# A change to a kernel

A Trainium2 kernel in raw Bass. Each change is traced through the code before it is run; then its result is given, and at the end why.

## The inputs

From the reference program:

~~~python
kernel_name = 'mk_adaln_ffn_d2_seqx_r4_f29fa9'
~~~

The reference program's inputs, by name, type and shape:

~~~text
x: float32 [8, 256, 1024]
condB_thresholds: float32 [8]
condB_deltas: float32 [8]
condB_zeropoints: float32 [8]
itok_B_0_2: int32 [8]
L0_ffn_router_w: float32 [4, 1024]
L0_ffn_A: float32 [4, 16, 1024]
L0_ffn_B: float32 [4, 1024, 16]
L1_cond_W: float32 [1024, 1024]
L1_cond_lora_A: float32 [5, 1024, 32]
L1_cond_lora_B_w: float32 [1024, 32]
L1_ffn_gate: float32 [8, 16]
L1_ffn_kernel: float32 [1024, 1024]
L1_ffn_bias: float32 [1024]
L1_ffn_lora_A: float32 [16, 32, 1024]
L1_ffn_lora_B: float32 [16, 1024, 32]
L1_ffn_lora_A_shared: float32 [32, 1024]
L1_ffn_lora_B_shared: float32 [1024, 32]
~~~

## The kernel

This version passes the check below.

~~~python
import numpy as np
import concourse.bass as bass
from concourse import mybir
F32 = mybir.dt.float32
F32R = mybir.dt.float32r
I16 = mybir.dt.int16
I32 = mybir.dt.int32
U8 = mybir.dt.uint8
ALU = mybir.AluOpType
ACT = mybir.ActivationFunctionType
AX = mybir.AxisListType.X
P = 128
BATCH = 8
TOK = 256
TT = TOK // P
D = 1024
KT = D // P
G = 8
E, R0 = 4, 16
ER = E * R0
RT = ER + E
R = 32
NL = 16
RG = P // NL
NG = R // RG
LAB = 5
HALF = D // 2
HALVES = 2
STEPS = HALVES * KT
BG = P // R
LEVELS = 63.0
TOP_K = 2.0
ZSLOTS = 4
KPARTS = 4
WARM, WARMUPS = 256, 9
LORA0 = 4.0
LORA1 = 0.5
def build(nc, a, out_t, itok):
    arena = [(nc.sbuf_base + 31) // 32 * 32]
    def place(name, shape, dt, at=None, after=0):
        size = int(np.prod(shape[1:])) * mybir.dt.size(dt)
        size = (size + 31) // 32 * 32
        if at is None:
            at = arena[0]
            arena[0] += size
        t = nc.alloc_sbuf_tensor_at(name, shape, dt, offset=at + after)
        return t[:], at
    p_hi, _ = place("p_hi", [P, HALVES, KT, HALF], F32R)
    p_lo, p_lo_at = place("p_lo", [P, HALVES, KT, HALF], F32R)
    p_hi_at = p_lo_at - HALVES * KT * HALF * 4
    half_bytes = KT * HALF * 4
    val, _ = place("val", [P, 4, KT, TOK], F32)
    absx, _ = place("absx", [P, KT, TOK], F32)
    level, _ = place("level", [P, 2, KT, TOK], I16)
    inside, _ = place("inside", [P, 2, KT, TOK], U8)
    xq, _ = place("xq", [P, 2, KT, TOK], F32)
    xs, xs_at = place("xs", [P, KT, TOK], F32)
    ost, ost_at = place("ost", [P, TT, D], F32)
    x_hi, x_hi_at = place("x_hi", [P, 2, KT, TOK], F32R)
    x_lo, x_lo_at = place("x_lo", [P, 2, KT, TOK], F32R)
    ub, ub_at = place("ub", [P, 2, KT, 2 * R], F32)
    tb, tb_at = place("tb", [P, 2, D], F32)
    ust, _ = place("ust", [P, 2, BATCH * R], F32)
    ab, ab_at = place("ab", [3 * R, 2, D], F32R)
    ab_raw, _ = place("ab_raw", [3 * R, 2, D], F32, x_lo_at)
    ra, _ = place("ra", [P, KT, RT], F32)
    bet, bet_at = place("bet", [P, KT, 2 * ER], F32)
    mg, _ = place("mg", [P, TT, 2 * ER], F32)
    zt, zt_at = place("zt", [P, ZSLOTS, TOK], F32)
    ident, _ = place("ident", [P, P], F32R)
    ones, _ = place("ones", [P, P], F32R)
    small, _ = place("small", [P, 3 * G + BATCH + RG], F32)
    par = small[:, 0:3 * G].rearrange("p (a g) -> p a g", a=3)
    gate_rep, gsel = small[:, 3 * G:3 * G + BATCH], small[:, 3 * G + BATCH:]
    thr, _ = place("thr", [P, G], F32)
    inv, _ = place("inv", [P, G], F32)
    shift, _ = place("shift", [P, G], F32)
    unshift, _ = place("unshift", [P, G], F32)
    width, _ = place("width", [P, G], F32)
    before, _ = place("before", [P, TT, E, E], F32)
    lg, _ = place("lg", [P, TT, E], F32)
    beats, _ = place("beats", [P, TT, E, E], F32)
    ties, _ = place("ties", [P, TT, E, E], F32)
    rank, _ = place("rank", [P, TT, E], F32)
    best, _ = place("best", [P, TT], F32)
    gap, _ = place("gap", [P, TT, E], F32)
    expo, _ = place("expo", [P, TT, E], F32)
    gates, _ = place("gates", [P, TT, E], F32)
    total, _ = place("total", [P, TT], F32)
    itok_sb, _ = place("itok_sb", [1, BATCH], I32)
    gmix, _ = place("gmix", [P, RG, BATCH], F32)
    la, _ = place("la", [P, NG, D], F32, p_hi_at)
    lb, _ = place("lb", [P, NG, D], F32, p_lo_at)
    kst, _ = place("kst", [P, KT, HALF], F32, p_hi_at, half_bytes)
    aefft, _ = place("aefft", [P, KT, BATCH * R], F32, p_lo_at, half_bytes)
    alt, _ = place("alt", [P, BATCH // BG, D], F32, p_lo_at, half_bytes + KT * BATCH * R * 4)
    kp_hi, _ = place("kp_hi", [P, KT, HALF], F32R, x_hi_at)
    kp_lo, _ = place("kp_lo", [P, KT, HALF], F32R, x_lo_at)
    bias_raw, _ = place("bias_raw", [P, D], F32, ab_at)
    bias, _ = place("bias", [P, D], F32R, ab_at, D * 4)
    w_bytes = KT * P * 4
    w_hi = [place(f"w_hi{i}", [P, KT, P], F32R, xs_at, 2 * i * w_bytes)[0] for i in range(2)]
    w_lo = [place(f"w_lo{i}", [P, KT, P], F32R, xs_at, (2 * i + 1) * w_bytes)[0] for i in range(2)]
    wst = [place(f"wst{i}", [P, KT, P], F32, at)[0] for i, at in enumerate((ub_at, bet_at))]
    ident_raw, _ = place("ident_raw", [P, P], F32, zt_at)
    tst, _ = place("tst", [P, 2, D], F32, tb_at)
    warm, _ = place("warm", [P, WARM], F32, tb_at)
    bw, bw_at = place("bw", [P, KT, P], F32)
    bu, _ = place("bu", [P, 2, 2 * R], F32, bw_at)
    cbd, _ = place("cbd", [P, BATCH // BG, P], F32, zt_at, TOK * 4)
    bdmask, _ = place("bdmask", [P, P], F32, zt_at, P * 4)
    bet_hi, _ = place("bet_hi", [P, KT, 2 * ER], F32R, ost_at)
    bet_lo, _ = place("bet_lo", [P, KT, 2 * ER], F32R, ost_at, KT * 2 * ER * 4)
    assert arena[0] <= nc.sbuf_usable_end, (arena[0], nc.sbuf_usable_end)
    t_dram = nc.dram_tensor("t_dram", (R, BATCH, D), F32).ap()
    u_dram = nc.dram_tensor("u_dram", (BATCH, P, KT, R), F32).ap()
    bank = [nc.alloc_psum_tensor(f"bank{i}", [P, HALF], F32)[:] for i in range(8)]
    obank, sbank, cols = bank[0:4], bank[4:6], bank[0:6]
    zbank, midbank = bank[6], bank[7]
    misc, cbank = zbank, midbank
    kring = [[sbank[0], sbank[1], zbank], [zbank, sbank[1]]]
    ubank = sbank[0][:, 0:BATCH * R]
    mgbank = midbank[:, HALF // 2:HALF]
    sem = nc.alloc_semaphore
    consts_in, lb_in, ab_in, bw_in, itok_in, alt_in, ra_in = (
        sem(n) for n in ("consts_in", "lb_in", "ab_in", "bw_in", "itok_in", "alt_in", "ra_in"))
    xq_in = [sem("xq_in0"), sem("xq_in1")]
    k2_in, w_in, bet_in = sem("k2_in"), [sem("w_in0"), sem("w_in1")], sem("bet_in")
    bias_in, x_done = sem("bias_in"), sem("x_done")
    ones_made, bias_hi_made, bias_made, taken = sem("ones_made"), sem("bias_hi_made"), sem("bias_made"), sem("taken")
    lora_in = [sem(f"lora_in{g}") for g in range(NG)]
    small_in, warm_made = sem("small_in"), sem("warm_made")
    k_part_in = [sem(f"k_part_in{i}") for i in range(KPARTS)]
    ab_hi_made, ab_lo_made = sem("ab_hi_made"), sem("ab_lo_made")
    xs_in, z_read = sem("xs_in"), sem("z_read")
    u_stored = [sem("u_stored0"), sem("u_stored1")]
    ub_in = [sem("ub_in0"), sem("ub_in1")]
    tb_in = [sem("tb_in0"), sem("tb_in1")]
    t_stored, v_moved = [sem("t_stored0"), sem("t_stored1")], sem("v_moved")
    out_stored = [sem("out_stored0"), sem("out_stored1")]
    ident_made = sem("ident_made")
    tables, table_step, gmix_made = sem("tables"), sem("table_step"), sem("gmix_made")
    afull, afree, tfull = sem("afull"), sem("afree"), sem("tfull")
    cfull, cbd_made = sem("cfull"), sem("cbd_made")
    vfull, v_made = sem("vfull"), sem("v_made")
    t_made = sem("t_made")
    kfull, k_sum, kp_hi_made, kp_lo_made = sem("kfull"), sem("k_sum"), sem("kp_hi_made"), sem("kp_lo_made")
    w_hi_made, w_lo_made = sem("w_hi_made"), sem("w_lo_made")
    ufull, u_made = sem("ufull"), sem("u_made")
    ofull, p_hi_made, ofree = sem("ofull"), sem("p_hi_made"), sem("ofree")
    abs_made, levels_made, raised = sem("abs_made"), sem("levels_made"), sem("raised")
    valued, masked, merged, q_made = sem("valued"), sem("masked"), sem("merged"), sem("q_made")
    mid_made, gate_step, gap_made, exp_made = sem("mid_made"), sem("gate_step"), sem("gap_made"), sem("exp_made")
    gates_made = sem("gates_made")
    mg_made, mgt_full, mgt_made = sem("mg_made"), sem("mgt_full"), sem("mgt_made")
    x_hi_made, x_lo_made = sem("x_hi_made"), sem("x_lo_made")
    bet_hi_made, bet_lo_made, bpfull, bp_made = sem("bet_hi_made"), sem("bet_lo_made"), sem("bpfull"), sem("bp_made")
    mg_zeroed = sem("mg_zeroed")
    bufull, bu_made = sem("bufull"), sem("bu_made")
    zfull, zt_made = sem("zfull"), sem("zt_made")
    XPARTS = 2
    XK = KT // XPARTS
    RING = len(obank)
    CRING = len(cols)
    N_CONST = 3
    TILES = TT * HALVES
    AHEAD = 5
    LAGS = [(2, 3, 4, 5, 6)] * 2 + [(2, 4, 5, 6, 7)] * (BATCH - 4) + [(1, 2, 3, 4, 5)] * 2
    TAKEN = [1, 1, 2, 1, 2, 2, 1, 1, 2, 1, 0, 1, 0, 1, 1, 1, 1, 1]
    ORDER = [(c, g) for c in range(BATCH) for g in range(G)]
    SLOTS = STEPS + BATCH * KT
    LAST = STEPS + BATCH * KT - 8
    rest, room = len(ORDER) - AHEAD - sum(TAKEN), LAST + 1 - len(TAKEN)
    TAKEN += [(i + 1) * rest // room - i * rest // room for i in range(room)]
    TAKEN += [0] * (SLOTS - len(TAKEN))
    starts = [AHEAD + sum(TAKEN[:i]) for i in range(SLOTS + 1)]
    GROUPS = [ORDER[starts[i]:starts[i + 1]] for i in range(SLOTS)] + [[]]
    DONE = [max([-1] + [i for i in range(SLOTS) if (c, G - 1) in GROUPS[i]]) for c in range(BATCH)]
    MID, RANK, GATE, TURN, OUT = {}, {}, {}, {}, {}
    for c, d in enumerate(DONE):
        mid_at, rank_at, gate_at, turn_at, out_at = LAGS[c]
        MID[d + mid_at], RANK[d + rank_at], GATE[d + gate_at], TURN[d + turn_at] = c, c, c, c
        OUT[d + out_at if c < ZSLOTS else max(d + out_at, STEPS + (c - ZSLOTS + 1) * KT)] = c
    OUT = {c: at for at, c in OUT.items()}
    OUT_AT = OUT
    OUT = {at: c for c, at in OUT_AT.items()}
    XAT, ZAT = (1, 3), 4
    LOADS = STEPS - 2
    def step_of(m):
        return m if m < KT else m + 2
    def load_of(n):
        return n if n < KT else 2 * KT - 1 - n if n < KT + 2 else n - 2
    def tile_of(n):
        return n if n < KT else STEPS - 1 - n
    def side(n):
        return n % 2 if n < KT else (n + 1) % 2
    def former(m):
        return {KT: KT - 1, KT + 1: KT - 2}.get(m, m - 2)
    ZEND = [max(b * KT - 1, OUT_AT[b] - STEPS) for b in range(BATCH)]
    CLOSE = [max(b * KT + 1, ZEND[b] + 1) for b in range(BATCH)]
    LAG = 3
    TAKE = [max(2 * q + 1, CLOSE[q // TILES]) + LAG for q in range(BATCH * TILES)]
    def slot(b, j):
        return STEPS + b * KT + j
    def acc(c):
        return c % 2
    def turn(c, g):
        return acc(c) if g == 0 else 2 + g % 2
    x_v, w_v, k_v = a["xt"], a["w"], a["k"]
    KO = KT // KPARTS
    with nc.allow_non_contiguous_dma(reason="rows of 1 KB and small constants"), nc.Block() as block:
        @block.gpsimd
        def _(pool):
            def quant_input(c):
                if c == 1:
                    pool.wait_ge(lb_in, 16)
                if c >= 2:
                    pool.wait_ge(levels_made, (c - 1) * G)
                    pool.wait_ge(abs_made, c - 1)
                pool.dma_start(xq[:, c % 2], x_v[c]).then_inc(xq_in[c % 2], 16)
            for c in range(BATCH):
                quant_input(c)
        @block.sync
        def _(sp):
            sp.dma_start(small, a["small"]).then_inc(small_in, 16)
            sp.dma_start(ab_raw, a["ab"]).then_inc(ab_in, 16)
            for g in range(NG):
                sp.dma_start(la[:, g], a["la"][:, g]).then_inc(lora_in[g], 16)
            sp.dma_start(bw, a["bw"]).then_inc(bw_in, 16)
            for i in range(KPARTS):
                sp.dma_start(kst[:, i * KO:(i + 1) * KO], k_v[0, :, i * KO:(i + 1) * KO]).then_inc(k_part_in[i], 16)
            for n in range(2):
                sp.dma_start(wst[n], w_v[n]).then_inc(w_in[n], 16)
            sp.dma_start(lb, a["lb"]).then_inc(lb_in, 16)
            for dst, name in ((bdmask, "bdmask"), (ident_raw, "ident"), (before, "before")):
                sp.dma_start(dst, a[name]).then_inc(consts_in, 16)
            sp.dma_start(itok_sb, itok).then_inc(itok_in, 16)
            sp.dma_start(ra, a["ra"]).then_inc(ra_in, 16)
            sp.wait_ge(itok_in, 16)
            label = [sp.value_load(itok_sb[0:1, b:b + 1], min_val=0, max_val=LAB - 1) for b in range(BATCH)]
            for b in range(BATCH):
                sp.dma_start(alt[b % BG * R:(b % BG + 1) * R, b // BG],
                             a["alt"][bass.ds(label[b], 1)].rearrange("o r i -> (o r) i")).then_inc(alt_in, 16)
            sp.wait_ge(kp_hi_made, KT)
            sp.wait_ge(kp_lo_made, KT)
            sp.wait_ge(vfull, 1)
            sp.dma_start(kst, k_v[1]).then_inc(k2_in, 16)
            for g in range(NG):
                sp.wait_ge(t_made, 2 * (g + 1))
                sp.dma_start(t_dram[g * RG:(g + 1) * RG].rearrange("r b d -> (r b) d"), tst[0:2 * R, g % 2]).then_inc(t_stored[g % 2], 16)
            def adapters(b):
                s = b % 2
                sp.dma_start(ub[:, s, :, 0:R], u_dram[b]).then_inc(ub_in[s], 16)
                sp.dma_start(ub[:, s, :, R:2 * R], a["al"][bass.ds(label[b], 1)].rearrange("o p k r -> p (o k) r")).then_inc(ub_in[s], 16)
            def rows(b):
                sp.dma_start(tb[0:R, b % 2], t_dram[:, b]).then_inc(tb_in[b % 2], 16)
            def u_store(i):
                sp.wait_ge(u_made, i + 1)
                sp.dma_start(u_dram[:, :, i].rearrange("b p r -> p b r"), ust[:, i % 2].rearrange("p (b r) -> p b r", b=BATCH)).then_inc(u_stored[i % 2], 16)
            for m in range(2, LOADS):
                n = step_of(m)
                sp.wait_ge(w_hi_made, former(m) + 1)
                sp.wait_ge(w_lo_made, former(m) + 1)
                sp.wait_ge(ufull, min(former(m) + 1, KT))
                sp.dma_start(wst[side(n)], w_v[tile_of(n)]).then_inc(w_in[side(n)], 16)
                if m - 2 < KT:
                    u_store(m - 2)
                if m == KT + 2:
                    for s in range(2):
                        sp.wait_ge(t_stored[s], 16 * NG // 2)
                    sp.wait_ge(kfull, HALVES * KT)
                    sp.wait_ge(v_made, HALVES)
                    for s in range(2):
                        sp.dma_start(tb[R:2 * R, s], tst[3 * R:4 * R, 0]).then_inc(v_moved, 16)
                        rows(s)
                    sp.dma_start(bias_raw, a["bias"]).then_inc(bias_in, 16)
            for s in range(2):
                sp.wait_ge(u_stored[s], 16 * KT // 2)
            sp.wait_ge(w_hi_made, LOADS - 1)
            sp.wait_ge(w_lo_made, LOADS - 1)
            sp.dma_start(bet, a["bet"]).then_inc(bet_in, 16)
            sp.wait_ge(w_hi_made, LOADS)
            sp.wait_ge(w_lo_made, LOADS)
            for b in range(2):
                adapters(b)
            sp.wait_ge(ofull, STEPS)
            sp.dma_start(xs, x_v[0]).then_inc(xs_in, 16)
            def xs_load(b):
                sp.wait_ge(x_lo_made, b * XPARTS)
                sp.wait_ge(z_read, b)
                sp.dma_start(xs, x_v[b]).then_inc(xs_in, 16)
                if b + 1 < BATCH:
                    adapters(b + 1)
            xs_load(1)
            for b in range(BATCH):
                if b + 2 < BATCH:
                    xs_load(b + 2)
                for t in range(TT):
                    sp.wait_ge(taken, b * TILES + (t + 1) * HALVES)
                    sp.dma_start(out_t[b, t], ost[:, t]).then_inc(out_stored[t], 16)
                if b + 2 < BATCH:
                    sp.wait_ge(ofull, STEPS + (b + 1) * TILES)
                    rows(b + 2)
            for t in range(TT):
                sp.wait_ge(out_stored[t], 16 * BATCH)
        @block.scalar
        def _(act):
            def magnitude(c):
                if c:
                    act.wait_ge(q_made, c)
                nc.scalar.activation(absx, xq[:, c % 2], ACT.Abs).then_inc(abs_made, 1)
            def levels(c, g):
                if g == 0:
                    act.wait_ge(xq_in[c % 2], 16 * (c // 2 + 1))
                if c * G + g >= 2:
                    act.wait_ge(raised, c * G + g - 1)
                nc.scalar.activation(level[:, g % 2], xq[:, c % 2], ACT.Copy, scale=inv[:, g:g + 1]).then_inc(levels_made, 1)
            def raise_levels(c, g):
                act.wait_ge(levels_made, c * G + g + 1)
                if g == 0 and c >= 2:
                    act.wait_ge(mid_made, c - 1)
                elif g >= 3:
                    act.wait_ge(merged, c * (G - 1) + g - 2)
                elif c and g:
                    act.wait_ge(merged, c * (G - 1) + 1 - g)
                nc.scalar.activation(val[:, turn(c, g)], level[:, g % 2], ACT.Relu, bias=shift[:, g:g + 1],
                                     scale=par[:, 1, g:g + 1]).then_inc(raised, 1)
            def quant(c, g):
                if g + 1 < G:
                    levels(c, g + 1)
                elif c + 1 < BATCH:
                    levels(c + 1, 0)
                raise_levels(c, g)
                if c and g == 1:
                    magnitude(c)
            def weight_hi(m):
                n = step_of(m)
                act.wait_ge(w_in[side(n)], 16 * (m // 2 + 1))
                if n >= 2:
                    act.wait_ge(ofull, n - 1)
                nc.scalar.activation(w_hi[side(n)], wst[side(n)], ACT.Copy).then_inc(w_hi_made, 1)
            def kp_split(h):
                for o in range(KT):
                    act.wait_ge(k_sum, h * KT + o + 1)
                    if h == 1 and o == 0:
                        act.wait_ge(ofull, KT)
                    nc.scalar.activation(kp_hi[:, o], kst[:, o], ACT.Copy).then_inc(kp_hi_made, 1)
            def v_rows(h):
                act.wait_ge(vfull, h + 1)
                nc.scalar.activation(tst[3 * R:4 * R, 0, h * HALF:(h + 1) * HALF], misc[3 * R:4 * R], ACT.Copy,
                                     scale=LORA1).then_inc(v_made, 1)
            def gate_exp(c):
                act.wait_ge(gap_made, c + 1)
                nc.scalar.activation(expo, gap, ACT.Exp).then_inc(exp_made, 1)
            def gated_out(c):
                act.wait_ge(mgt_full, c + 1)
                if c >= ZSLOTS:
                    act.wait_ge(ofull, STEPS + (c - ZSLOTS + 1) * TILES)
                nc.scalar.activation(zt[2 * R:P, c % ZSLOTS], mgbank[ER:2 * ER, 0:TOK], ACT.Copy).then_inc(mgt_made, 1)
            def x_part(c, p):
                act.wait_ge(xs_in, 16 * (c + 1))
                if c < 2:
                    act.wait_ge(ofull, STEPS)
                else:
                    act.wait_ge(x_done, c - 1)
                part = slice(p * XK, (p + 1) * XK)
                nc.scalar.activation(x_hi[:, c % 2, part], xs[:, part], ACT.Copy).then_inc(x_hi_made, 1)
            def bu_out(c):
                act.wait_ge(bufull, c + 1)
                if c >= 2:
                    act.wait_ge(zfull, c - 1)
                nc.scalar.activation(bu[2 * R:P, c % 2], zbank[ER:2 * ER, TOK:TOK + 2 * R], ACT.Copy).then_inc(bu_made, 1)
            def bp_out(s):
                for h in range(HALVES):
                    act.wait_ge(bpfull, h + 1)
                    act.wait_ge(v_moved, 32)
                    nc.scalar.activation(tb[2 * R:P, s, h * HALF:(h + 1) * HALF], sbank[h][ER:2 * ER], ACT.Copy).then_inc(bp_made, 1)
            def bias_hi():
                act.wait_ge(bias_in, 16)
                nc.scalar.activation(bias, bias_raw, ACT.Copy).then_inc(bias_hi_made, 1)
            def out_tile(n):
                c, (t, h) = n // TILES, divmod(n % TILES, HALVES)
                act.wait_ge(ofull, STEPS + n + 1)
                if c:
                    act.wait_ge(out_stored[t], 16 * c)
                nc.scalar.activation(ost[:, t, h * HALF:(h + 1) * HALF], cols[n % CRING], ACT.Copy).then_inc(taken, 1)
            def rows_out(n):
                g, h = divmod(n, HALVES)
                act.wait_ge(tfull, n + 1)
                if g >= 2 and h == 0:
                    act.wait_ge(t_stored[g % 2], 16 * (g // 2))
                nc.scalar.activation(tst[0:2 * R, g % 2, h * HALF:(h + 1) * HALF], obank[n % RING][0:2 * R],
                                     ACT.Copy).then_inc(t_made, 1)
            act.wait_ge(ab_in, 16)
            nc.scalar.activation(ab, ab_raw, ACT.Copy).then_inc(ab_hi_made, 1)
            act.wait_ge(tables, 1)
            levels(0, 0)
            raise_levels(0, 0)
            levels(0, 1)
            raise_levels(0, 1)
            for m in range(KT // 2):
                act.wait_ge(afull, m + 1)
                for i in range(2):
                    last = nc.scalar.activation(
                        aefft[:, 2 * m + i].rearrange("p (b g r) -> p b g r", b=BATCH, g=NG),
                        obank[m][:, i * BATCH * R:(i + 1) * BATCH * R].rearrange("p (g r b) -> p b g r", g=NG, b=BATCH), ACT.Copy)
                last.then_inc(afree, 1)
            magnitude(0)
            levels(0, 2)
            weight_hi(0)
            kp_split(0)
            quant(*ORDER[2])
            act.wait_ge(consts_in, 16 * N_CONST)
            nc.scalar.activation(ident, ident_raw, ACT.Copy).then_inc(ident_made, 1)
            weight_hi(1)
            quant(*ORDER[3])
            v_rows(0)
            for n in range(NG * HALVES):
                rows_out(n)
                if n == NG - 1:
                    quant(*ORDER[4])
            for c, g in GROUPS[0]:
                quant(c, g)
            def p_out(n):
                act.wait_ge(ofull, n + 1)
                h, i = n // KT, tile_of(n)
                nc.scalar.activation(p_hi[:, h, i], obank[n % RING], ACT.Copy).then_inc(p_hi_made, 1)
            for n in range(STEPS):
                if n == KT:
                    kp_split(1)
                if n and n + 1 < STEPS and n + 1 not in (KT, KT + 1):
                    weight_hi(load_of(n + 1))
                if n < KT:
                    act.wait_ge(ufull, n + 1)
                    if n >= 2:
                        act.wait_ge(u_stored[n % 2], 16 * (n // 2))
                    nc.scalar.activation(ust[:, n % 2], ubank, ACT.Copy).then_inc(u_made, 1)
                if n:
                    p_out(n - 1)
                if n == KT:
                    v_rows(1)
                if n == STEPS - 1:
                    act.wait_ge(ofull, STEPS - 1)
                    act.wait_ge(bet_in, 16)
                    nc.scalar.activation(bet_hi, bet, ACT.Copy).then_inc(bet_hi_made, 1)
                if n in OUT:
                    gated_out(OUT[n])
                if n == STEPS - 2:
                    bias_hi()
                for c, g in GROUPS[n + 1]:
                    quant(c, g)
                if n in RANK:
                    gate_exp(RANK[n])
            p_out(STEPS - 1)
            for p in range(XPARTS):
                x_part(0, p)
            for c, g in GROUPS[STEPS + 1]:
                quant(c, g)
            bp_out(0)
            bu_out(0)
            for q in range(BATCH * KT + LAG + 1):
                b, j = divmod(q, KT)
                if q - 1 in ZEND:
                    z = ZEND.index(q - 1)
                    act.wait_ge(zfull, z + 1)
                    if z >= ZSLOTS:
                        act.wait_ge(ofull, STEPS + (z - ZSLOTS + 1) * TILES)
                    nc.scalar.activation(zt[0:2 * R, z % ZSLOTS], zbank[0:2 * R, 0:TOK], ACT.Copy).then_inc(zt_made, 1)
                if q == 1:
                    bp_out(1)
                for n in range(BATCH * TILES):
                    if TAKE[n] == q:
                        out_tile(n)
                if slot(b, j) in OUT:
                    gated_out(OUT[slot(b, j)])
                if 0 < q < BATCH * KT:
                    for c, g in GROUPS[slot(b, j) + 1]:
                        quant(c, g)
                if slot(b, j) in RANK:
                    gate_exp(RANK[slot(b, j)])
                if b + 1 < BATCH and j in XAT:
                    x_part(b + 1, XAT.index(j))
                if b + 1 < BATCH and j == ZAT:
                    bu_out(b + 1)
            for n in range(BATCH * TILES):
                if TAKE[n] > BATCH * KT + LAG:
                    out_tile(n)
        @block.vector
        def _(dve):
            def value(c, g):
                dve.wait_ge(raised, c * G + g + 1)
                v = val[:, turn(c, g)]
                nc.vector.tensor_scalar(v, v, width[:, g:g + 1], unshift[:, g:g + 1], ALU.min, ALU.add).then_inc(valued, 1)
            def mask(c, g):
                if g == 1:
                    dve.wait_ge(abs_made, c + 1)
                    if c:
                        dve.wait_ge(merged, c * (G - 1))
                elif g >= 3:
                    dve.wait_ge(merged, c * (G - 1) + g - 2)
                nc.vector.tensor_scalar(inside[:, g % 2], absx, thr[:, g - 1:g], None, ALU.is_le).then_inc(masked, 1)
            def merge(c, g):
                dve.wait_ge(valued, c * G + g + 1)
                dve.wait_ge(masked, c * (G - 1) + g)
                if g >= 2:
                    dve.wait_ge(merged, c * (G - 1) + g - 1)
                nc.vector.copy_predicated(val[:, acc(c)], inside[:, g % 2], val[:, turn(c, g)]).then_inc(merged, 1)
            def finish(c):
                dve.wait_ge(merged, (c + 1) * (G - 1))
                nc.vector.scalar_tensor_tensor(val[:, acc(c)], absx, thr[:, G - 1:G], val[:, acc(c)],
                                               ALU.is_gt, ALU.mult).then_inc(q_made, 1)
            def quant(c, g):
                value(c, g)
                if g == 1:
                    mask(c, 1)
                if g and g + 1 < G:
                    mask(c, g + 1)
                if g:
                    merge(c, g)
                if g + 1 == G:
                    finish(c)
            def weight_lo(m):
                n = step_of(m)
                dve.wait_ge(w_hi_made, m + 1)
                if n >= 2:
                    dve.wait_ge(ofull, n - 1)
                nc.vector.tensor_tensor(w_lo[side(n)], wst[side(n)], w_hi[side(n)].bitcast(F32), ALU.subtract).then_inc(w_lo_made, 1)
            def k_add(h, o):
                if h:
                    dve.wait_ge(k2_in, 16)
                else:
                    dve.wait_ge(k_part_in[o // KO], 16)
                dve.wait_ge(kfull, h * KT + o + 1)
                nc.vector.tensor_tensor(kst[:, o], kring[h][o % len(kring[h])], kst[:, o], ALU.add).then_inc(k_sum, 1)
            def kp_lo_part(h):
                for o in range(KT):
                    dve.wait_ge(kp_hi_made, h * KT + o + 1)
                    nc.vector.tensor_tensor(kp_lo[:, o], kst[:, o], kp_hi[:, o].bitcast(F32), ALU.subtract).then_inc(kp_lo_made, 1)
            nc.vector.memset(warm, 1.0).then_inc(warm_made, 1)
            nc.vector.memset(ones.bitcast(F32), 1.0).then_inc(ones_made, 1)
            dve.wait_ge(small_in, 16)
            nc.vector.max(thr, par[:, 0])
            nc.vector.reciprocal(inv, par[:, 1])
            nc.vector.tensor_scalar(width, par[:, 1], LEVELS, None, ALU.mult)
            nc.vector.tensor_tensor(shift, par[:, 1], par[:, 2], ALU.mult).then_inc(table_step, 1)
            dve.wait_ge(table_step, 1)
            nc.vector.tensor_scalar(unshift, shift, -1.0, None, ALU.mult).then_inc(tables, 1)
            nc.vector.tensor_tensor(gmix, gate_rep.unsqueeze(1).to_broadcast([P, RG, BATCH]),
                                    gsel.unsqueeze(2).to_broadcast([P, RG, BATCH]), ALU.mult).then_inc(gmix_made, 1)
            nc.vector.memset(mg[:, :, 0:ER], 0.0).then_inc(mg_zeroed, 1)
            GATE_STEPS = 10
            def then(ins, n):
                ins.then_inc(gate_step, 1)
                dve.wait_ge(gate_step, n)
            def order(c):
                n = c * GATE_STEPS
                mid = midbank[:, 0:TT * RT].rearrange("p (t m) -> p t m", t=TT)
                dve.wait_ge(mid_made, c + 1)
                then(nc.vector.tensor_copy(lg, mid[:, :, ER:RT]), n + 1)
                then(nc.vector.reduce_max(best, lg, AX), n + 2)
                nc.vector.tensor_tensor(gap, lg, best.unsqueeze(2).to_broadcast([P, TT, E]), ALU.subtract).then_inc(gap_made, 1)
                mine = lg.unsqueeze(3).to_broadcast([P, TT, E, E])
                other = lg.unsqueeze(2).to_broadcast([P, TT, E, E])
                then(nc.vector.tensor_tensor(ties, other, mine, ALU.is_equal), n + 3)
                then(nc.vector.tensor_tensor(ties, ties, before, ALU.mult), n + 4)
                then(nc.vector.tensor_tensor(beats, other, mine, ALU.is_gt), n + 5)
                then(nc.vector.tensor_tensor(beats, beats, ties, ALU.add), n + 6)
                then(nc.vector.reduce_sum(rank, beats, AX), n + 7)
            def gate(c):
                n = c * GATE_STEPS
                mid = midbank[:, 0:TT * RT].rearrange("p (t m) -> p t m", t=TT)
                dve.wait_ge(exp_made, c + 1)
                then(nc.vector.scalar_tensor_tensor(gates, rank, TOP_K, expo, ALU.is_lt, ALU.mult), n + 8)
                then(nc.vector.reduce_sum(total, gates, AX), n + 9)
                then(nc.vector.reciprocal(total, total), n + 10)
                nc.vector.scalar_tensor_tensor(gates, gates, LORA0, total.unsqueeze(2).to_broadcast([P, TT, E]),
                                               ALU.mult, ALU.mult).then_inc(gates_made, 1)
                dve.wait_ge(gates_made, c + 1)
                nc.vector.tensor_tensor(mg[:, :, ER:2 * ER].rearrange("p t (e r) -> p t e r", e=E), mid[:, :, 0:ER].rearrange("p t (e r) -> p t e r", e=E),
                                        gates.unsqueeze(3).to_broadcast([P, TT, E, R0]), ALU.mult).then_inc(mg_made, 1)
            def x_part(c, p):
                dve.wait_ge(x_hi_made, c * XPARTS + p + 1)
                part = slice(p * XK, (p + 1) * XK)
                nc.vector.tensor_tensor(x_lo[:, c % 2, part], xs[:, part], x_hi[:, c % 2, part].bitcast(F32),
                                        ALU.subtract).then_inc(x_lo_made, 1)
            dve.wait_ge(ab_hi_made, 1)
            lo_a, lo_b = slice(R, 2 * R), slice(2 * R, 3 * R)
            nc.vector.tensor_tensor(ab[lo_a, 0], ab_raw[lo_a, 0], ab[lo_a, 0].bitcast(F32), ALU.subtract).then_inc(ab_lo_made, 1)
            nc.vector.tensor_tensor(ab[lo_b, 1], ab_raw[lo_b, 1], ab[lo_b, 1].bitcast(F32), ALU.subtract).then_inc(ab_lo_made, 1)
            value(0, 0)
            value(0, 1)
            mask(0, 1)
            k_add(0, 0)
            k_add(0, 1)
            mask(0, 2)
            k_add(0, 2)
            merge(0, 1)
            for o in range(3, KT):
                k_add(0, o)
            weight_lo(0)
            kp_lo_part(0)
            quant(*ORDER[2])
            dve.wait_ge(cfull, 1)
            dve.wait_ge(consts_in, 16 * N_CONST)
            for q in range(BATCH // BG):
                last = nc.vector.scalar_tensor_tensor(cbd[:, q], cbank[:, q * P:(q + 1) * P], LORA1, bdmask, ALU.mult, ALU.mult)
            last.then_inc(cbd_made, 1)
            weight_lo(1)
            quant(*ORDER[3])
            quant(*ORDER[4])
            def ranks(k):
                if k in RANK:
                    order(RANK[k])
                if k in GATE:
                    gate(GATE[k])
            def p_out(n):
                dve.wait_ge(p_hi_made, n + 1)
                h, i = n // KT, tile_of(n)
                nc.vector.tensor_tensor(p_lo[:, h, i], obank[n % RING], p_hi[:, h, i].bitcast(F32), ALU.subtract).then_inc(ofree, 1)
            for n in range(STEPS):
                if 0 < n < KT:
                    k_add(1, n - 1)
                if n == KT:
                    kp_lo_part(1)
                if n and n + 1 < STEPS and n + 1 not in (KT, KT + 1):
                    weight_lo(load_of(n + 1))
                if n:
                    p_out(n - 1)
                if n == STEPS - 1:
                    dve.wait_ge(bet_hi_made, 1)
                    nc.vector.tensor_tensor(bet_lo, bet, bet_hi.bitcast(F32), ALU.subtract).then_inc(bet_lo_made, 1)
                if n == KT - 1:
                    k_add(1, n)
                for c, g in GROUPS[n]:
                    quant(c, g)
                ranks(n)
            p_out(STEPS - 1)
            for p in range(XPARTS):
                x_part(0, p)
            dve.wait_ge(bias_hi_made, 1)
            nc.vector.tensor_tensor(bias[R:2 * R], bias_raw[R:2 * R], bias[R:2 * R].bitcast(F32),
                                    ALU.subtract).then_inc(bias_made, 1)
            for b in range(BATCH):
                for j in range(KT):
                    ranks(slot(b, j))
                    for c, g in GROUPS[slot(b, j)]:
                        quant(c, g)
                    if b + 1 < BATCH and j - 1 in XAT:
                        x_part(b + 1, XAT.index(j - 1))
        @block.tensor
        def _(pe):
            mm = nc.tensor.matmul
            gm = gmix.rearrange("p r b -> p (r b)")
            def keep_warm(n):
                for _ in range(n):
                    mm(obank[3][:, 0:WARM], warm[:, 0:P], warm, start=True, stop=True)
            pe.wait_ge(warm_made, 1)
            keep_warm(WARMUPS)
            pe.wait_ge(gmix_made, 1)
            def k_update(h, o):
                if h:
                    pe.wait_ge(v_made, 1)
                ring = len(kring[h])
                if h or o >= ring:
                    pe.wait_ge(k_sum, h * KT + max(o - ring + 1, 0))
                mm(kring[h][o % ring], ab[:, 0, o * P:(o + 1) * P], ab[:, 1, h * HALF:(h + 1) * HALF],
                   start=True, stop=True).then_inc(kfull, 1)
            def v_product(h):
                pe.wait_ge(k_sum, (h + 1) * KT)
                if h == 0:
                    pe.wait_ge(bw_in, 16)
                else:
                    pe.wait_ge(v_made, 1)
                for o in range(KT):
                    last = mm(misc, bw[:, o], kst[:, o], start=o == 0, stop=o == KT - 1)
                last.then_inc(vfull, 1)
            for g in range(NG):
                pe.wait_ge(lora_in[g], 16)
                for o in range(KT):
                    at = o % 2 * BATCH * R + g * BATCH * RG
                    last = mm(obank[o // 2][:, at:at + BATCH * RG], la[:, g, o * P:(o + 1) * P], gm, start=True, stop=True)
                    if g == NG - 1 and o % 2:
                        last.then_inc(afull, 1)
            pe.wait_ge(ab_lo_made, 2)
            for o in range(3):
                k_update(0, o)
            pe.wait_ge(bw_in, 16)
            pe.wait_ge(afree, KT // 2)
            for o in range(KT):
                last = mm(cbank[:, 0:BATCH * R], bw[:, o], aefft[:, o], start=o == 0, stop=o == KT - 1)
            last.then_inc(cfull, 1)
            for o in range(3, 6):
                k_update(0, o)
            keep_warm(3)
            for o in range(6, KT):
                k_update(0, o)
            keep_warm(4)
            v_product(0)
            pe.wait_ge(lb_in, 16)
            for n in range(NG * HALVES):
                g, h = divmod(n, HALVES)
                if n >= RING:
                    pe.wait_ge(t_made, n - RING + 1)
                mm(obank[n % RING][0:2 * R], gm, lb[:, g, h * HALF:(h + 1) * HALF], start=True, stop=True).then_inc(tfull, 1)
            def mid(c):
                pe.wait_ge(q_made, c + 1)
                pe.wait_ge(ra_in, 16)
                if c:
                    pe.wait_ge(mgt_made, c)
                for t in range(TT):
                    for k in range(KT):
                        last = mm(midbank[:, t * RT:(t + 1) * RT], val[:, acc(c), k, t * P:(t + 1) * P], ra[:, k],
                                  start=k == 0, stop=k == KT - 1)
                last.then_inc(mid_made, 1)
            def gated_turn(c):
                pe.wait_ge(mg_made, c + 1)
                if c == 0:
                    pe.wait_ge(mg_zeroed, 1)
                for t in range(TT):
                    last = mm(mgbank[:, t * P:(t + 1) * P], mg[:, t], ident.bitcast(F32), start=True, stop=True)
                last.then_inc(mgt_full, 1)
            def z_begin(c):
                t = c % 2
                pe.wait_ge(ub_in[t], 32 * (c // 2 + 1))
                pe.wait_ge(bet_in, 16)
                if c:
                    pe.wait_ge(zt_made, c)
                    pe.wait_ge(bu_made, c)
                for k in range(KT):
                    last = mm(zbank[ER:2 * ER, TOK:TOK + 2 * R], bet[:, k, ER:2 * ER], ub[:, t, k], start=k == 0, stop=k == KT - 1)
                last.then_inc(bufull, 1)
                pe.wait_ge(xs_in, 16 * (c + 1))
                for k in range(KT):
                    last = mm(zbank[0:2 * R, 0:TOK], ub[:, t, k], xs[:, k], start=k == 0, stop=False)
                last.then_inc(z_read, 1)
            def z_end(c):
                pe.wait_ge(bu_made, c + 1)
                pe.wait_ge(mgt_made, c + 1)
                mm(zbank[0:2 * R, 0:TOK], bu[2 * R:P, c % 2], zt[2 * R:P, c % ZSLOTS], start=False, stop=True).then_inc(zfull, 1)
            pe.wait_ge(ident_made, 1)
            pe.wait_ge(alt_in, 16 * BATCH)
            pe.wait_ge(cbd_made, 1)
            for n in range(STEPS):
                h, i = n // KT, tile_of(n)
                if h == 0:
                    pe.wait_ge(w_in[n % 2], 16 * (n // 2 + 1))
                    if i:
                        pe.wait_ge(u_made, i)
                    else:
                        pe.wait_ge(k_sum, KT)
                    for o in range(KT):
                        mm(ubank, wst[n % 2][:, o], aefft[:, o], start=o == 0, stop=False)
                    for q in range(BATCH // BG):
                        last = mm(ubank[:, q * P:(q + 1) * P], alt[:, q, i * P:(i + 1) * P], cbd[:, q],
                                  start=False, stop=q == BATCH // BG - 1)
                    last.then_inc(ufull, 1)
                    if n == KT - 1:
                        k_update(1, n)
                    if n in MID:
                        mid(MID[n])
                pe.wait_ge(w_lo_made, load_of(n) + 1)
                if n < RING:
                    pe.wait_ge(t_made, NG * HALVES - RING + 1 + n)
                else:
                    pe.wait_ge(ofree, n - RING + 1)
                for o in range(KT):
                    if n % KT == 0:
                        pe.wait_ge(kp_lo_made, h * KT + o + 1)
                    mm(obank[n % RING], w_hi[side(n)][:, o], kp_hi[:, o], start=o == 0, stop=False)
                    mm(obank[n % RING], w_hi[side(n)][:, o], kp_lo[:, o], start=False, stop=False)
                    if o == 0 and i * P // HALF == h:
                        mm(obank[n % RING][:, i * P % HALF:i * P % HALF + P], ident, ident, start=False, stop=False)
                    last = mm(obank[n % RING], w_lo[side(n)][:, o], kp_hi[:, o], start=False, stop=o == KT - 1)
                last.then_inc(ofull, 1)
                if n < KT - 1:
                    k_update(1, n)
                if n == KT - 1:
                    v_product(1)
                if n in MID and h:
                    mid(MID[n])
                if n in TURN:
                    gated_turn(TURN[n])
            pe.wait_ge(bet_lo_made, 1)
            pe.wait_ge(k_sum, HALVES * KT)
            for h in range(HALVES):
                for o in range(KT):
                    k = tile_of(h * KT + o)
                    pe.wait_ge(ofree, h * KT + o + 1)
                    mm(sbank[h], bet_hi[:, k], p_hi[:, h, k], start=o == 0, stop=False)
                    mm(sbank[h], bet_hi[:, k], p_lo[:, h, k], start=False, stop=False)
                    last = mm(sbank[h], bet_lo[:, k], p_hi[:, h, k], start=False, stop=o == KT - 1)
                last.then_inc(bpfull, 1)
            z_begin(0)
            z_end(0)
            def close(n):
                c, (t, h) = n // TILES, divmod(n % TILES, HALVES)
                mm(cols[n % CRING], zt[:, c % ZSLOTS, t * P:(t + 1) * P], tb[:, c % 2, h * HALF:(h + 1) * HALF],
                   start=False, stop=True).then_inc(ofull, 1)
            for q in range(BATCH * KT):
                b, j = divmod(q, KT)
                n, part = divmod(q, 2)
                s, (t, h) = b % 2, divmod(n % TILES, HALVES)
                if j == 0:
                    pe.wait_ge(x_lo_made, (b + 1) * XPARTS)
                if part == 0:
                    if n < RING:
                        pe.wait_ge(ofree, STEPS)
                    elif n < CRING:
                        pe.wait_ge(bp_made, 2 * HALVES)
                    else:
                        pe.wait_ge(taken, n - CRING + 1)
                o, at = cols[n % CRING], slice(t * P, (t + 1) * P)
                if part == 0:
                    if n == 0:
                        pe.wait_ge(ones_made, 1)
                        pe.wait_ge(bias_made, 1)
                    mm(o, ones, bias[:, h * HALF:(h + 1) * HALF], start=True, stop=False)
                for k in range(part * KT // 2, (part + 1) * KT // 2):
                    mm(o, x_hi[:, s, k, at], p_hi[:, h, k], start=False, stop=False)
                    mm(o, x_hi[:, s, k, at], p_lo[:, h, k], start=False, stop=False)
                    last = mm(o, x_lo[:, s, k, at], p_hi[:, h, k], start=False, stop=False)
                if j == KT - 1:
                    last.then_inc(x_done, 1)
                if q in ZEND:
                    z_end(ZEND.index(q))
                if q in CLOSE:
                    c = CLOSE.index(q)
                    pe.wait_ge(zt_made, c + 1)
                    pe.wait_ge(tb_in[c % 2], 16 * (c // 2 + 1))
                    pe.wait_ge(v_moved, 32)
                    pe.wait_ge(bp_made, HALVES * min(c + 1, 2))
                    for m in range(c * TILES, min((c + 1) * TILES, (q + 1) // 2)):
                        close(m)
                elif part and q > CLOSE[b]:
                    close(n)
                if slot(b, j) in MID:
                    mid(MID[slot(b, j)])
                if slot(b, j) in TURN:
                    gated_turn(TURN[slot(b, j)])
                if b + 1 < BATCH and j == ZAT:
                    z_begin(b + 1)
def kernel(**inputs):
    import concourse.bacc as bacc
    from concourse.bass_utils import run_bass_kernel_spmd
    v = {k: np.asarray(x) for k, x in inputs.items()}
    c = np.ascontiguousarray
    i4, i16 = np.arange(E), np.arange(P)
    before = np.broadcast_to((i4[None, :] < i4[:, None]).astype(np.float32), (P, TT, E, E))
    arrays = {
        "xt": c(v["x"].reshape(BATCH, TOK, KT, P).transpose(0, 3, 2, 1)),
        "small": c(np.concatenate([
            np.broadcast_to(np.concatenate([v["condB_thresholds"], v["condB_deltas"], v["condB_zeropoints"]]), (P, 3 * G)),
            np.tile(v["L1_ffn_gate"].T, (RG, 1)), (i16[:, None] // NL == np.arange(RG)[None, :]).astype(np.float32)], axis=1)),
        "ra": c(np.concatenate([v["L0_ffn_A"].reshape(ER, D), v["L0_ffn_router_w"]]).reshape(RT, KT, P).transpose(2, 1, 0)),
        "bet": c(np.tile(v["L0_ffn_B"].reshape(E, KT, P, R0).transpose(2, 1, 0, 3).reshape(P, KT, ER), (1, 1, 2))),
        "w": c(v["L1_cond_W"].reshape(KT, P, KT, P).transpose(2, 1, 0, 3)),
        "k": c(v["L1_ffn_kernel"].reshape(KT, P, HALVES, HALF).transpose(2, 1, 0, 3)),
        "ab": c(np.tile(np.stack([v["L1_ffn_lora_A_shared"], v["L1_ffn_lora_B_shared"].T], 1), (3, 1, 1))),
        "la": c(v["L1_ffn_lora_A"].transpose(1, 0, 2).reshape(NG, P, D).transpose(1, 0, 2)),
        "lb": c(v["L1_ffn_lora_B"].transpose(2, 0, 1).reshape(NG, P, D).transpose(1, 0, 2)),
        "bw": c(np.tile(v["L1_cond_lora_B_w"].reshape(KT, P, R).transpose(1, 0, 2), (1, 1, BG))),
        "al": c(v["L1_cond_lora_A"].reshape(LAB, KT, P, R).transpose(0, 2, 1, 3)),
        "alt": c(v["L1_cond_lora_A"].transpose(0, 2, 1)),
        "bias": c(np.where((i16 % P == 0)[:, None] | (i16 == R)[:, None], v["L1_ffn_bias"][None, :], np.float32(0))),
        "bdmask": (i16[:, None] // R == i16[None, :] // R).astype(np.float32),
        "ident": np.eye(P, dtype=np.float32),
        "before": c(before),
        "itok": c(v["itok_B_0_2"].reshape(1, BATCH)),
    }
    nc = bacc.Bacc("TRN2", target_bir_lowering=False, num_devices=1, dynamic_dma_scratch_size=4096)
    aps = {k: nc.dram_tensor(f"{k}_in", x.shape, mybir.dt.from_np(x.dtype), kind="ExternalInput").ap() for k, x in arrays.items()}
    out_t = nc.dram_tensor("out_t", (BATCH, TT, P, D), F32, kind="ExternalOutput").ap()
    itok = aps.pop("itok")
    build(nc, aps, out_t, itok)
    r = run_bass_kernel_spmd(nc, [{f"{k}_in": x for k, x in arrays.items()}], core_ids=[0])
    return r.results[0]["out_t"].reshape(BATCH, TOK, D)
~~~

## The check

Each version is built for the chip and then run in the instruction-level simulator with its race detector on. The run must end, and the outputs must be finite and agree with the reference within bounds. A version can fail by a data race, a semaphore race, a deadlock, NaN or inf, wrong values, a read of memory that it has not written, or a refusal by the build. The simulator fills memory that was never written with NaN and refuses most reads of bytes that still belong to an earlier tile.

## Change 1, to the kernel above

~~~diff
--- before.py
+++ after.py
@@ -73,6 +73,7 @@
     par = small[:, 0:3 * G].rearrange("p (a g) -> p a g", a=3)
     gate_rep, gsel = small[:, 3 * G:3 * G + BATCH], small[:, 3 * G + BATCH:]
     thr, _ = place("thr", [P, G], F32)
+    edge, _ = place("edge", [P, G], F32)
     inv, _ = place("inv", [P, G], F32)
     shift, _ = place("shift", [P, G], F32)
     unshift, _ = place("unshift", [P, G], F32)
@@ -150,6 +151,7 @@
     ofull, p_hi_made, ofree = sem("ofull"), sem("p_hi_made"), sem("ofree")
     abs_made, levels_made, raised = sem("abs_made"), sem("levels_made"), sem("raised")
     valued, masked, merged, q_made = sem("valued"), sem("masked"), sem("merged"), sem("q_made")
+    act_masked, thr_made, edge_made = sem("act_masked"), sem("thr_made"), sem("edge_made")
     mid_made, gate_step, gap_made, exp_made = sem("mid_made"), sem("gate_step"), sem("gap_made"), sem("exp_made")
     gates_made = sem("gates_made")
     mg_made, mgt_full, mgt_made = sem("mg_made"), sem("mgt_full"), sem("mgt_made")
@@ -184,6 +186,9 @@
     OUT = {c: at for at, c in OUT.items()}
     OUT_AT = OUT
     OUT = {at: c for c, at in OUT_AT.items()}
+    ACT_MASKS = (3, 6)
+    def dve_masks(c, g):
+        return c * (G - 1 - len(ACT_MASKS)) + g - sum(m <= g for m in ACT_MASKS)
     XAT, ZAT = (1, 3), 4
     LOADS = STEPS - 2
     def step_of(m):
@@ -325,7 +330,14 @@
                     act.wait_ge(merged, c * (G - 1) + 1 - g)
                 nc.scalar.activation(val[:, turn(c, g)], level[:, g % 2], ACT.Relu, bias=shift[:, g:g + 1],
                                      scale=par[:, 1, g:g + 1]).then_inc(raised, 1)
+            def mask(c, g):
+                act.wait_ge(edge_made, 1)
+                act.wait_ge(abs_made, c + 1)
+                act.wait_ge(merged, c * (G - 1) + g - 2)
+                nc.scalar.activation(inside[:, g % 2], absx, ACT.Sign, bias=edge[:, g - 1:g], scale=-1.0).then_inc(act_masked, 1)
             def quant(c, g):
+                if g in ACT_MASKS:
+                    mask(c, g)
                 if g + 1 < G:
                     levels(c, g + 1)
                 elif c + 1 < BATCH:
@@ -501,7 +513,10 @@
                 nc.vector.tensor_scalar(inside[:, g % 2], absx, thr[:, g - 1:g], None, ALU.is_le).then_inc(masked, 1)
             def merge(c, g):
                 dve.wait_ge(valued, c * G + g + 1)
-                dve.wait_ge(masked, c * (G - 1) + g)
+                if g in ACT_MASKS:
+                    dve.wait_ge(act_masked, c * len(ACT_MASKS) + ACT_MASKS.index(g) + 1)
+                else:
+                    dve.wait_ge(masked, dve_masks(c, g))
                 if g >= 2:
                     dve.wait_ge(merged, c * (G - 1) + g - 1)
                 nc.vector.copy_predicated(val[:, acc(c)], inside[:, g % 2], val[:, turn(c, g)]).then_inc(merged, 1)
@@ -513,7 +528,7 @@
                 value(c, g)
                 if g == 1:
                     mask(c, 1)
-                if g and g + 1 < G:
+                if g and g + 1 < G and g + 1 not in ACT_MASKS:
                     mask(c, g + 1)
                 if g:
                     merge(c, g)
@@ -539,8 +554,10 @@
             nc.vector.memset(warm, 1.0).then_inc(warm_made, 1)
             nc.vector.memset(ones.bitcast(F32), 1.0).then_inc(ones_made, 1)
             dve.wait_ge(small_in, 16)
-            nc.vector.max(thr, par[:, 0])
+            nc.vector.max(thr, par[:, 0]).then_inc(thr_made, 1)
             nc.vector.reciprocal(inv, par[:, 1])
+            dve.wait_ge(thr_made, 1)
+            nc.vector.scalar_tensor_tensor(edge, thr, 1.5 * 2.0 ** -24, thr, ALU.mult, ALU.add).then_inc(edge_made, 1)
             nc.vector.tensor_scalar(width, par[:, 1], LEVELS, None, ALU.mult)
             nc.vector.tensor_tensor(shift, par[:, 1], par[:, 2], ALU.mult).then_inc(table_step, 1)
             dve.wait_ge(table_step, 1)
~~~

### Trace

1. The hunks in order.
 - `edge` is placed, [P, 8] F32, 32 bytes per partition, after `thr`.
 - Three semaphores are added: `act_masked`, `thr_made`, `edge_made`.
 - `ACT_MASKS = (3, 6)` and `dve_masks(c, g)` are added.
 - The scalar engine gains `mask(c, g)`: it reads `absx` and `edge`, writes `inside[:, g % 2]`, and runs at the front of `quant` for g = 3 and 6.
 - Vector `merge` waits on `act_masked` or on a renumbered `masked`.
 - Vector `quant` skips its own mask when g+1 is 3 or 6.
 - The vector prologue increments `thr_made`, waits on it, and computes `edge`.

2. Space. Up to `x_lo`: p_hi and p_lo 65536, val 32768, absx 8192, level 8192, inside 4096, xq 16384, xs 8192, ost 8192, x_hi and x_lo 32768, giving 184320. Then ub 4096, tb 8192, ust 2048, ab 8192, ra 2176, bet 4096, mg 1024, zt 4096, ident and ones 1024, small 160 give 219424. The five parameter tables add 160, the gate tiles from `before` to `total` 608, itok 32, gmix 256, bw 4096: 224576. With `edge` it is 224608. The Trainium skill's SBUF page gives 224 KiB active, 229376; less the 4096 of scratch requested is 225280, leaving 672 bytes. The exact `nc.sbuf_base` is not printed, so a small base is all that can be absorbed. Aliases that assume adjacency (xs/ost/x_hi for `w_hi`, p_hi/p_lo) sit before `thr`; later ones use returned addresses and shift with them.

3. Who writes `edge` before its first read? `nc.vector.max(thr, par[:, 0]).then_inc(thr_made, 1)`, then `dve.wait_ge(thr_made, 1)`, then the `scalar_tensor_tensor` incrementing `edge_made`. The wait is needed, since the Vector page of the Trainium skill says program order does not make a same-engine read after write safe. The scalar engine waits `edge_made >= 1`. All three operands are [P, 8] F32 in SBUF, legal on the vector engine. The later `table_step` wait and `tables` increment are unchanged, so `inv`, `shift` and `width` keep their ordering.

4. Is `edge` the right number? With thr = m·2^e, m in [1, 2), the addend is m·0.75 ulp, from 0.75 up to just below 1.5 ulp. The sum rounds to the next float above thr in every case, also after rounding of the product: the largest m gives about 1.5 − 2^-23. So `edge - absx` is positive exactly when absx ≤ thr, zero when absx equals edge, negative above. A zero threshold would break this, but indices 2 and 5 are third and sixth of eight descending values; thresholds are presumably positive, their draw is not printed.

5. `masked` counts. Vector masks for each c are g = 1, 2, 4, 5, 7: five. `dve_masks` gives c*5 + 1, 2, 3, 4, 5 for those g (4−1=3, 5−1=4, 7−2=5). For c = 0, merge(0,1) waits 1, merge(0,2) waits 2, merge(0,4) waits 3. For c = 7, merge(7,7) waits 40, the total. All increments come from one in-order engine, so the k-th count names the k-th mask. The prologue calls mask(0,1), mask(0,2) explicitly, neither in `ACT_MASKS`.

6. `act_masked` counts. merge(0,3) waits 1, merge(0,6) waits 2, merge(7,6) waits 16. The scalar engine issues two per c in `ORDER`, with (0,3) by `quant(*ORDER[3])`. Hand-written scalar prologue covers only g = 0, 1, so no mask is skipped. The counts match.

7. Slots of `inside`. mask(c,3) writes slot 1, last read by merge(c,1); it waits merged c*7+1, exactly that merge. mask(c,6) writes slot 0, last read by merge(c,4); it waits c*7+4. In the other direction, vector mask(c,5) writes slot 1 after waiting c*7+3, merge(c,3), which itself waited for the scalar write. mask(c+1,2) writes slot 0 with no wait of its own, but mask(c+1,1) directly ahead waits merged (c+1)*7, past merge(c,6). mask(c,4) waits c*7+2, its slot's last reader. All orderings close.

8. Is `absx` stable under the scalar mask? magnitude(c) increments `abs_made`, awaited at c+1. magnitude(c+1) waits q_made c+1, and `finish(c)` waits all seven merges, including those that waited `act_masked`. Ordered both ways.

9. Can the new scalar waits form a cycle? mask(c,g) waits merged c*7+g−2, the same threshold that raise_levels(c,g) already has for g ≥ 3 in the same `quant`. Now levels(c,g+1) sits behind it. merge(c,1) needs valued through (c,1), hence raised (c,1), already issued; it needs nothing of level g+1 = 4. For g = 6, merge(c,4) needs raised (c,4), issued two quants earlier. On the first trip, merge(0,1) comes after k_add(0,2), which needs `kfull` 3 from the tensor engine's first three updates; magnitude(0) precedes kp_split on the scalar engine. merge(c,3) needs the scalar mask, which precedes raise_levels(c,3), which value(c,3) needs anyway. No cycle.

10. Legality of the scalar instruction. `ACT.Sign` on F32 SBUF, a [P, 1] bias pointer, immediate scale −1.0, U8 output in SBUF; the PSUM narrow-write rule does not touch it. The activation pages list sign with a 1 ULP budget, and say the back end places a table load before an activation that needs one. Nothing hand-written manages table sets.

11. What does −1.0 become in U8? If it saturates to 0, the mask is {0, 1} and equals `is_le`. If it wraps to 255, `copy_predicated` would take every element at g = 3 and 6, and elements above the threshold would get the wrong group: finite but wrong. The Trainium skill does not say how float to unsigned conversion treats negatives. No printed line of the passing kernel settles this: `level` is signed and the old mask produced only 0 and 1. This remains the open risk; a clamping converter is the likelier behaviour.

12. Weighing. Counts, slots, `absx` lifetime, wait graph and space close. The riskiest new access is the scalar write of `inside`, closed by `act.wait_ge(merged, c * (G - 1) + g - 2)` and by merge's `act_masked` wait. The residual fault would be wrong values from the negative sign in U8, ahead of a tight but apparently sufficient space margin. The forecast is a pass, with that conversion as the main doubt.

Verdict before the run: it passes the check (chance of passing: 73 in 100).

### Result

The version passed the check. It also gave the right result on a Trainium2 chip.

## Why change 1 passed

A near version deadlocked:

~~~text
DeadlockException: Deadlock detected!
simulate(): machine quiescent with 41 timeline(s) still parked — deadlock:
  Core 0: ACT waits for DVE, DVE waits for ACT.
  Core 0: ACT is stuck at I-627 (Activation, kernel.py:337): merged (Sem172) is 10 and must be >= 11. DVE I-1445 (Co
~~~

From that version to this one:

~~~diff
--- before.py
+++ after.py
@@ -337,4 +337,6 @@
                 nc.scalar.activation(inside[:, g % 2], absx, ACT.Sign, bias=edge[:, g - 1:g], scale=-1.0).then_inc(act_masked, 1)
             def quant(c, g):
+                if g in ACT_MASKS:
+                    mask(c, g)
                 if g + 1 < G:
                     levels(c, g + 1)
@@ -344,6 +346,4 @@
                 if c and g == 1:
                     magnitude(c)
-                if g + 1 in ACT_MASKS:
-                    mask(c, g + 1)
             def weight_hi(m):
                 n = step_of(m)
~~~

The place that could most easily break is where the scalar engine waits for `merged` inside `mask`. The call stands at the front of `quant(c, g)`, so `act.wait_ge(merged, c * (G - 1) + g - 2)` asks only for the count that `raise_levels(c, g)` in the same call already asks for. It moves that wait ahead of `levels(c, g + 1)`, which the awaited merge does not need.

The near version called `mask(c, g + 1)` at the end of `quant(c, g)`. Its message says `merged` is 10 and must be >= 11; 11 is 1*7 + 4, so the mask is (1, 6), waiting for merge(1, 4). By `TAKEN`, GROUPS[5] is (1, 4), (1, 5), and the scalar engine runs it in step 4. The vector engine runs merge(1, 4) only in step 5, behind `weight_lo(6)` and `p_out(4)`. These need `weight_hi(6)` and the scalar `p_out(4)`, both of scalar step 5, behind the stuck mask. The vector wait is likely `w_hi_made` >= 7; the message is cut before naming it.

In the passing version mask(1, 6) belongs to GROUPS[6], in scalar step 5 after those two. The rule, from the code: whatever the awaited work, and the work queued ahead of it on its own engine, takes from the waiting engine must be issued there before the wait.

The trace in hindsight. The forecast was right. Step 9 decided it: the mask has "the same threshold that raise_levels(c,g) already has". It did not trace `weight_lo` and `p_out` in the step loop, which the near run shows to be the danger.

Step 6 is false in "Hand-written scalar prologue covers only g = 0, 1": `levels(0, 2)` is also called by hand. No mask is lost, since 2 is not in `ACT_MASKS`.

Step 2 rested on the unprinted `nc.sbuf_base`; the build settles that the space suffices. Its list "xs/ost/x_hi for `w_hi`" names one tile too many: the four weight tiles of 4096 bytes fill `xs` and `ost` and end before `x_hi`, which changes nothing here. Step 11 guessed at a clamp: the passes in the simulator and on the chip settle that the predicates give right results for the inputs run, not which byte −1.0 becomes. The threshold draw in step 4 stays unprinted.

To carry over. When a mask moves to an engine that runs one group ahead of its consumer, check for each trip that its wait names only merges for which that engine has already issued both their inputs and those of the weight and evacuation work queued ahead of them.
